# A change to a kernel

A Trainium2 kernel in raw Bass. Each change is traced through the code before it is run; then its result is given, and at the end why.

## The inputs

From the reference program:

~~~python
kernel_name = 'mk_macaron_d1_jaxref_r8_19b785'
_drawn_inputs = setup_inputs
def setup_inputs(seed: int=0):
    np.random.seed(seed)
    _w = jnp.asarray
    def _L0_attn_setup():
        import jax, jax.numpy as jnp
        from jax import lax
        import numpy as np
        D_MODEL, D_INNER, D_STATE, D_CONV, DT_RANK = (128, 256, 16, 4, 64)
        B, L = (2, 128)
        key = jax.random.key(seed)
        ks = jax.random.split(key, 10)
        s = lambda *sh: 1.0 / np.sqrt(sh[0])
        return {'x': jax.random.normal(ks[0], (B, L, D_MODEL), jnp.float32), 'W_in': jax.random.normal(ks[1], (D_MODEL, 2 * D_INNER), jnp.float32) * s(D_MODEL), 'conv_w': jax.random.normal(ks[2], (D_INNER, D_CONV), jnp.float32) * s(D_CONV), 'conv_b': jax.random.normal(ks[3], (D_INNER,), jnp.float32) * 0.1, 'W_x': jax.random.normal(ks[4], (D_INNER, DT_RANK + 2 * D_STATE), jnp.float32) * s(D_INNER), 'W_dt': jax.random.normal(ks[5], (DT_RANK, D_INNER), jnp.float32) * s(DT_RANK), 'b_dt': jax.random.uniform(ks[6], (D_INNER,), jnp.float32, -4.0, -2.0), 'A_log': jnp.log(jnp.broadcast_to(jnp.arange(1, D_STATE + 1, dtype=jnp.float32), (D_INNER, D_STATE))), 'D_param': jnp.ones((D_INNER,), jnp.float32), 'W_out': jax.random.normal(ks[7], (D_INNER, D_MODEL), jnp.float32) * s(D_INNER)}
    _L0_attn_in = _L0_attn_setup()
    def _L0_ffn_setup():
        import jax, jax.numpy as jnp
        import numpy as np
        B, S, H = (2, 128, 128)
        E, F = (8, 512)
        GATE_TEMP = 0.1
        key = jax.random.key(seed)
        ks = jax.random.split(key, 6)
        s_h = 1.0 / np.sqrt(H)
        s_f = 1.0 / np.sqrt(F)
        return {'hidden_states': jax.random.normal(ks[0], (B, S, H), dtype=jnp.float32), 'w_router': jax.random.normal(ks[1], (H, E), dtype=jnp.float32) * s_h, 'w_gating': jax.random.normal(ks[2], (H, E), dtype=jnp.float32) * s_h, 'w_gate': jax.random.normal(ks[3], (E, H, F), dtype=jnp.float32) * s_h, 'w_up': jax.random.normal(ks[4], (E, H, F), dtype=jnp.float32) * s_h, 'w_down': jax.random.normal(ks[5], (E, F, H), dtype=jnp.float32) * s_f}
    _L0_ffn_in = _L0_ffn_setup()
    _d = {'L0_attn_x': _L0_attn_in['x'], 'L0_attn_W_in': _L0_attn_in['W_in'], 'L0_attn_conv_w': _L0_attn_in['conv_w'], 'L0_attn_conv_b': _L0_attn_in['conv_b'], 'L0_attn_W_x': _L0_attn_in['W_x'], 'L0_attn_W_dt': _L0_attn_in['W_dt'], 'L0_attn_b_dt': _L0_attn_in['b_dt'], 'L0_attn_A_log': _L0_attn_in['A_log'], 'L0_attn_D_param': _L0_attn_in['D_param'], 'L0_attn_W_out': _L0_attn_in['W_out'], 'L0_ffn_w_router': _L0_ffn_in['w_router'], 'L0_ffn_w_gating': _L0_ffn_in['w_gating'], 'L0_ffn_w_gate': _L0_ffn_in['w_gate'], 'L0_ffn_w_up': _L0_ffn_in['w_up'], 'L0_ffn_w_down': _L0_ffn_in['w_down']}
    _x0 = _d['L0_attn_x']
    _d['L0_attn_x'] = jax.random.normal(jax.random.fold_in(jax.random.key(seed), 1), (4, 1024, 128), dtype=_x0.dtype)
    del _x0
    return _d
def setup_inputs(seed=0):
    import zlib
    import numpy as np
    out = dict(_drawn_inputs(seed))
    spreads = {'L0_attn_D_param': (1.0, 0.2)}
    factors = {}
    for name, (base, spread) in spreads.items():
        noise = np.random.default_rng([zlib.crc32(name.encode()), seed]).standard_normal(out[name].shape)
        drawn = base * np.exp(spread * noise) if base else spread * noise
        out[name] = jnp.asarray(drawn.astype(out[name].dtype))
    for name, factor in factors.items():
        out[name] = (out[name] * factor).astype(out[name].dtype)
    return out
~~~

## The kernel

This version passes the check below. Parts that the changes do not touch are left out, as marked.

~~~python
from contextlib import ExitStack
import numpy as np
import concourse.bass as bass
from concourse import mybir
ALU = mybir.AluOpType
ACT = mybir.ActivationFunctionType
AX = mybir.AxisListType
F32 = mybir.dt.float32
F32R = mybir.dt.float32r
P = 128
T = 512
NT = 8
SUB = T // P
E = 8
FC = 4
SLOTS = E * FC
NS = 16
RT = 64
LAG = 2
AHEAD = 2
NH = LAG + AHEAD + 2
XR = 5
NA = 3
NG = AHEAD + 1
NB = 4 - NG
HR = 4
YR = 2
BR = 3
WARM = (T, T, T // 2)
EPS_LN = 1e-5
EPS_CW = 1e-9
ORDER = [(0, 0), (0, 1), (0, 2), (0, 3), (1, 0), (0, 4), (1, 1), (0, 5), (1, 2), (0, 6), (0, 7), (1, 3), (1, 4), (1, 5), (1, 6), (1, 7)]
NPOS = len(ORDER)
ENDS = (0, NPOS - 1)
POSITION = {kt: p for p, kt in enumerate(ORDER)}
PREP = 8
LATER = 8
LOADR = 2
LATE = 24
LEAD = 1.4
LAST = 2
FIRST = 2.0
CALM = 1.0
EVERY = 3
SOONER = NS // 2
LATEST = 0.2
SIGNAL = {"pe": .14, "v": .12, "a": .15, "p": .1}
BURST = 2
HURRY = 0
QUICK = [("x2", NT - 1)]
FIRST_BY_VECTOR = (2, 3, 1)
SPARE = 1.0
SUMMED_LATE = 8
SUMMED_LAST = 4.5
TURN_SUMMED = 1.0
LANDED = 5.5
MARGIN = 0.0
SETTLED = 2.0
SUMMED = 10.0
SETS = (32, 33, 34)
STORED = 7.0
LOADED = 8.0
WEIGH = 0.6
TURNS = {0: range(2, 6), 1: range(1, 5), 14: range(3, 8), 15: range(0, 7)}
EASY = 0.4
SPLIT = 2
SPLITS = {0: range(2, 6), 1: range(1, 5), 14: range(3, 8), 15: range(0, 7)}
TURNED = [p * E + e for p in TURNS for e in TURNS[p]]
SPLIT_EXPERTS = [p * E + e for p in SPLITS for e in SPLITS[p]]
TURN_BEGINS = {p * E + TURNS[p][0]: p for p in TURNS}
TURN_ENDS = {p * E + TURNS[p][-1]: p for p in TURNS}
TURN_SUMS = {p * E + TURNS[p][-1]: p for p in TURNS if p == NPOS - 1}
TURNED_SLOTS = {g * FC + c: k * FC + c for k, g in enumerate(SPLIT_EXPERTS) for c in range(FC)}
PAIR = FC // 2
PAIRS = (64,448)
MERGED = [i for i in range(0, NPOS * SLOTS, 2) if PAIRS[0] <= i < PAIRS[1]]
H_DONE = [i + 1 - sum(m < i for m in MERGED) for i in range(NPOS * SLOTS)]
BUFFERED = [g for g in range(NPOS * E) if not (g % E == E - 1 and g // E in ENDS)]
BY_TRANSFER = [g for g in BUFFERED if g not in TURN_BEGINS and g not in TURN_SUMS]
HI_RING = 2
LOW_PAIRS = [i for i in MERGED if i in TURNED_SLOTS]
LOW_DONE = {i: n + 1 - sum(m < i for m in LOW_PAIRS) for i, n in TURNED_SLOTS.items()}
BEGIN_LATER = 3
TURN_LATER = 2
WEIGHED_LATER = {g: BEGIN_LATER if g in TURN_BEGINS else TURN_LATER for g in TURNED if g not in TURN_ENDS}
ROWS = 4.0
def timetable():
    steps = []
    scalar_weighs, scalar_rounds, scalar_splits = set(), set(), set()
    clock = {"pe": 0.0, "v": 0.0, "a": 0.0, "p": 0.0}
    free = [(0.0, b, None) for b in range(NB)]
    def step(*what, after=0.0, **work):
        steps.append(what)
        for e, c in work.items():
            clock[e] = max(clock[e], after) + c
            after = clock[e] + SIGNAL[e]
        return after
    def give(b, sem, value, at):
        free.append((at, b, (sem, value)))
        free.sort(key=lambda f: f[0])
    def until(at):
        while clock["pe"] < at:
            yield False
    def until_v(at):
        while max(clock["v"], clock["pe"]) < at:
            yield False
    def take():
        while not free or free[0][0] > clock["pe"]:
            yield False
        return free.pop(0)[1:]
    ln = {"lock": False}
    xn = {"by": None, "lock": False, "at": 0.0}
    x1, x2, ready, scanned = {}, {}, {}, {}
    prepared = set()
    norms = [0]
    def rows_of_x():
        while xn["lock"] or clock["pe"] < xn["at"]:
            yield False
        xn["lock"] = True
    def norm(b, what):
        while ln["lock"]:
            yield False
        ln["lock"] = True
        q = norms[0]
        norms[0] += 1
        if what[0] == "x":
            yield from until(loaded_x.get(what[1], 0.0))
        yield from rows_of_x()
        yield from calm()
        if q == 0:
            at = step("ln_first", b, after=3.5, v=1.2, a=.2)
            at = step("ln_first_x", b, after=at, v=1.0, a=.5)
            yield "first"
        elif what in QUICK:
            at = step("ln_quick", q, b, xn["by"], what, after=clock["pe"], v=1.5, p=1.2)
            yield from until_v(at)
            at = step("ln_quick_x", q, b, after=at, v=.7, a=.9)
        else:
            at = step("ln_sum", q, b, xn["by"], what, after=clock["pe"], a=1.6)
            yield True
            yield from calm()
            at = step("ln_square", q, b, after=at, a=1.6, p=2.0)
            yield from until(at + .3)
            at = step("ln_x", q, b, after=at, a=1.5)
        ln["lock"] = False
        yield from until(at + 0.7)
        bk = yield from take()
        at = step("ln_t", q, bk, pe=.6)
        xn.update(by=("m_tr", q + 1), lock=False)
        return q, bk[0], at
    def prep(p):
        kind, t = ORDER[p]
        q, b, at = yield from norm(t % XR, ("x", t) if kind == 0 else ("x2", t))
        at = step("p_xh", p, q, b, after=at, a=.52)
        yield from until_v(at + LATEST)
        at = step("p_xl", p, b, after=at, v=.61)
        give(b, "v_xl", p + 1, at)
        inputs.add(p)
        yield "inputs"
        yield from until(at)
        bk = yield from take()
        at = step("p_logits", p, bk, pe=.55, a=1.2)
        give(bk[0], "a_lr", p + 1, at)
        yield "logits"
        yield from until_v(at)
        at = step("p_max", p, bk[0], after=at, v=.65, p=.5)
        yield True
        if p == 0:
            yield from until(at + FIRST)
        yield from calm()
        at = step("p_exp", p, after=at, a=3.0)
        at = step("p_norm", p, after=at, p=2.4)
        yield from until_v(at)
        at = step("p_cw", p, after=at, v=.35)
        if p in TURNS:
            streams["rows"] = weights_rows(p, at)
    def weigh(g):
        if g in TURNED:
            moved = {"p": .9} if g in BY_TRANSFER else {}
            at = step("acc", g, after=clock["pe"] + SIGNAL["pe"], v=.61, **moved)
            weighed_at[g] = at + 5.0
            if g in TURN_SUMS:
                at = step("t_sum", g, after=at, v=.61) + TURN_SUMMED
            elif g in TURN_ENDS:
                at += SUMMED_LATE if g % E < E - 1 else SUMMED_LAST
            if g in TURN_ENDS:
                streams["turn"] = turn_back(TURN_ENDS[g], at)
            return at
        if g % E < E - 1 or g // E not in ENDS:
            if clock["a"] < clock["pe"] + WEIGH:
                scalar_weighs.add(g)
            work = {"a": 1.1} if g in scalar_weighs else {"v": .61}
            at = step("acc", g, after=clock["pe"] + SIGNAL["pe"], **work, p=.9)
            weighed_at[g] = at + 5.0
            return at + (8.0 if g % E == E - 1 else 0.0)
        return step("acc", g, after=clock["pe"] + SIGNAL["pe"], v=.9)
    def weights_rows(p, at):
        yield from until(at + ROWS)
        bk = yield from take()
        at = step("cw_t", p, bk, after=at, pe=.15, a=.3)
        give(bk[0], "a_ct", list(TURNS).index(p) + 1, at)
        step("cw_store", p)
        rows_at[p] = at + 1.0
    def turn_back(p, at):
        yield from until(at)
        while clock["pe"] + .7 < max(weighed_at.values()):
            yield False
        bk = yield from take()
        at = step("t_tr", p, bk, after=at, pe=.5)
        yield from until_v(max(at, max(weighed_at.values())))
        turned_at[p] = at = step("t_add", p, bk[0], after=at, v=.61)
        give(bk[0], "v_at", list(TURNS).index(p) + 1, at)
    def tail(p):
        kind, t = ORDER[p]
        if p * E + E - 1 in TURNED:
            weigh(p * E + E - 1)
        while "turn" in streams:
            yield False
        at = turned_at[p] if p * E + E - 1 in TURNED else weigh(p * E + E - 1)
        if kind == 0:
            x1[t] = at
        else:
            yield from until(at)
            step("out", t)
            stored_out[t] = clock["pe"]
    def before(t):
        haste.add("before")
        q, b, at = yield from norm(t % XR, ("x1", t))
        haste.clear()
        at = step("b_xn", t, q, b, after=at, a=.52)
        yield from until_v(at + LATEST)
        at = step("b_xl", t, q, b, after=at, v=.75)
        give(b, "v_rm", t + 1, at)
        yield from until(at)
        for j in range(2):
            bk = yield from take()
            win_at = step("b_in", t, j, bk, pe=.69, a=1.04)
            give(bk[0], "a_win", 4 * t + j + 1, win_at)
            yield True
        yield from until_v(win_at)
        step("b_halo", t, v=.2)
        for q in range(3):
            for j in range(2):
                at = step("b_conv", t, q, j, v=.67)
                if q != 1:
                    yield True
            if q < 2:
                bk = yield from take()
                give(bk[0], "a_win", 4 * t + q + 3, step("b_in", t, q + 2, bk, pe=.69, a=.52))
                yield True
        yield from until(at - .5)
        for j in range(2):
            at = step("b_silu", t, j, after=at, a=.62)
        yield True
        yield from until(at)
        yield from rows_of_x()
        bk = yield from take()
        at = step("b_x", t, bk, xn["by"], pe=1.75, a=.9)
        step("bc_store", t)
        xn.update(by=("c_bcd", 16 * (t + 1)), lock=False, at=at + 2.0)
        stored.add(t)
        yield from until_v(at + LATEST)
        at = step("b_dtl", t, bk[0], after=at, v=.61)
# ... lines 264 to 271 left out
        at = step("b_soft", t, after=at, a=4.5)
# ... lines 273 to 277 left out
        at = step("b_dx", t, after=at, v=1.2 if t else 2.4)
# ... lines 279 to 291 left out
    def decays(must=False):
        m = decayed[0]
        if m < NT * NS and m // NS in dt_at and m + BURST <= done[0] + NA and (must or (
                dt_at[m // NS] < clock["pe"] + .5 and clock["a"] < clock["pe"] + CALM)):
            at = step("s_da", m, after=dt_at[m // NS], a=2.56 + 1.24 * BURST)
            for k in range(BURST):
                decay_at[m + k] = at
            decayed[0] = m + BURST
    def calm():
        while clock["a"] > clock["pe"] + CALM:
            yield False
    def bc_loads(upto):
        while loaded[0] < upto and loaded[0] // NS in stored:
            step("bc_load", loaded[0])
            loaded[0] += 1
    def scans(t):
        def enter(n):
            step("s_b", t, n, v=1.17)
# ... lines 310 to 313 left out
        for n in range(NS):
# ... lines 315 to 328 left out
            for j in range(2):
                if m < NT * NS - LAST:
                    clock["p"] = max(clock["p"], at, y_at[j]) + .9
                    y_at[j] = clock["p"] + LANDED
            passed[0] = n
# ... lines 334 to 340 left out
    def closing(t):
        yield from until_v(scanned[t])
        at = step("s_yz", t, v=1.17 if t < NT - 1 else 3.5)
        yield True
        yield from until(at)
        bk = yield from take()
        at = step("s_out", t, bk, after=at, pe=1.78)
        put.add(t)
        yield from until_v(at)
        at = step("s_add", t, bk[0], after=at, v=.61)
        give(bk[0], "v_x2", t + 1, at)
        x2[t] = at
    def run(gen):
        for _ in gen:
            clock["pe"] += .2
    streams = {}
    rows_at, turned_at, weighed_at = {}, {}, {}
    asked_x, stored_out, loaded_x = set(), {}, {}
    asked = [0]
    def row_loads():
        while asked[0] < len(TURNED):
            g = TURNED[asked[0]]
            u = BUFFERED.index(g)
            if rows_at.get(g // E, clock["pe"]) >= clock["pe"] or (
                    u >= YR and weighed_at.get(BUFFERED[u - YR], clock["pe"]) >= clock["pe"]):
                break
            step("cw_load", g)
            asked[0] += 1
    begun = {"before": 0, "scans": 0, "closing": 0}
    def advance(k):
        if k not in streams:
            return None
        w = next(streams[k], "end")
        if w == "end":
            del streams[k]
        return w
# ... lines 377 to 390 left out
    def side(but=None):
        mamba_streams()
        for k in ("rows", "turn", "tail", "prep", "closing"):
            while k != but and advance(k) is True:
                pass
        decays()
        turn[0] += 1
        if HURRY and "scans" not in streams and not begun["scans"]:
            advance("before")
        elif "scans" in streams and (haste or turn[0] % (EVERY if passed[0] < SOONER else 1) == 0):
            advance("before")
        fill(clock["pe"] + LEAD + 1.0)
    def fill(at):
        while clock["v"] + SPARE < at:
            mamba_streams()
            if advance("scans") is not True and advance("before") is not True:
                break
    def finish(k, there=lambda: False):
        while k in streams and not there():
            advance(k)
            if k in streams and not there():
                side(k)
                clock["pe"] += .3
# ... lines 414 to 423 left out
    def gate_of(i):
        at = step("first_g", i, after=sil_at.get(i - NG, 0.0), pe=.69)
        sil_at[i] = step("silu", i, after=at, a=.52)
    for i in range(AHEAD):
        gate_of(i)
    streams["prep"] = opening
    total = NPOS * SLOTS
    nd = 0
    hi_at, split_at, u_at = {}, {}, {}
    lows = set()
    def high(i):
        if clock["a"] < h_at[i] + EASY:
            scalar_rounds.add(i)
            hi_at[i] = step("h_hi", i, after=h_at[i], a=.53)
            if i - 1 not in MERGED:
                low(i - 1)
        else:
            if i - 1 not in MERGED:
                low(i - 1)
            hi_at[i] = step("h_hi", i, after=h_at[i], v=.35)
    def low(i):
        if i in hi_at and i not in lows:
            n = 2 if i in LOW_PAIRS else 1
            lows.update(range(i, i + n))
            step("h_lo", i, n, after=hi_at[i + n - 1], v=.07 + .53 * n)
    def split(i):
        if clock["a"] < clock["pe"] + EASY:
            scalar_splits.add(i)
            at = step("wd_hi", i, a=.31)
        else:
            at = step("wd_hi", i, v=.2)
        return at
    def gates(i):
        if i + AHEAD < total and i + AHEAD != FC:
            gate_of(i + AHEAD)
            side()
    def rounds(i):
        if i in TURNED_SLOTS:
            high(i)
        else:
            low(i - 1)
    def ups(i):
# ... lines 466 to 470 left out
        n = 2 if i - 1 in MERGED else 1
        clock["v"] = max(clock["v"], u_at[i], sil_at[i]) + .08 + .53 * n
        steps.append(("h", i + 1 - n, n))
        for k in range(i + 1 - n, i + 1):
# ... lines 475 to 481 left out
    def downs(i):
# ... lines 483 to 520 left out
        if i in SETS:
            step("set", SETS.index(i), v=1.4)
        if r >= LOADR and p + 1 < NPOS and ORDER[p + 1][0] == 0:
            t = ORDER[p + 1][1]
            if t >= XR and t not in asked_x and t - XR in stored_out:
                asked_x.add(t)
                loaded_x[t] = max(clock["pe"], stored_out[t - XR] + STORED) + LOADED
                step("x_load", t)
        if p + 1 < NPOS and r >= (PREP if p != 1 else LATER) and p + 1 not in prepared:
            kind, t = ORDER[p + 1]
            if kind == 1 and r == LATE:
# ... lines 532 to 554 left out
    for i in range(nd, total):
        step("down", i, pe=.9)
    run(tail(NPOS - 1))
    return steps, scalar_weighs, scalar_rounds, scalar_splits
class Waits:
    def __init__(self, engine):
        self.engine, self.passed = engine, {}
    def wait_ge(self, sem, value):
        if self.passed.get(id(sem), 0) < value:
            self.passed[id(sem)] = value
            self.engine.wait_ge(sem, value)
def macaron_program(nc, x, W_in, conv_w, conv_b, W_x, W_dt, b_dt, A_log, D_param, W_out,
                    w_router, w_gating, w_gate, w_up, w_down, const, out):
    xf = x.rearrange("b (t j p) d -> (b t) p j d", t=2, j=SUB)
    of = out.rearrange("b (t j p) d -> (b t) p j d", t=2, j=SUB)
    steps, scalar_weighs, scalar_rounds, scalar_splits = timetable()
    with ExitStack() as ctx:
        def sb(name, shape, dt=F32):
            return ctx.enter_context(nc.sbuf_tensor(name, shape, dt))
        WG = sb("WG", [P, 2, E, T], F32R)
        WU = sb("WU", [P, 2, E, T], F32R)
        WD = sb("WD", [P, E, FC, P])
        WI = sb("WI", [P, 2, T], F32R)
        WX = sb("WX", [P, 2, 96])
        WT = sb("WT", [P, 2, 256], F32R)
        WO = sb("WO", [P, 2, P])
        WR = sb("WR", [P, 16])
        CON = sb("CON", [P, P])
# ... lines 583 to 587 left out
        XT = sb("XT", [P, XR, SUB, P])
        XN = sb("XN", [P, SUB, P])
        WRH = sb("WRH", [P, 2, 32], F32R)
        LR = sb("LR", [P, P])
        LT = sb("LT", [P, SUB, 32])
        XH = sb("XH", [P, 2, 2, T], F32R)
        YE = sb("YE", [P, YR, SUB, P])
        at_hb = nc.sbuf_base
        HB = sb("HB", [P, NH, T])
        HL = nc.alloc_sbuf_tensor_at("HL", [P, NH, T], F32R, offset=at_hb)
        HI = sb("HI", [P, HI_RING, T], F32R)
        WDS = sb("WDS", [P, 2, 2, PAIR, P], F32R)
        AT = sb("AT", [P, T])
        CWD = nc.dram_tensor("CWD", [len(TURNS), SUB * E, P], F32).ap()
# ... lines 602 to 616 left out
        CW = sb("CW", [P, 2, SUB, E])
        sm = sb("sm", [P, SUB])
        BCD = nc.dram_tensor("BCD", [2, 2, NS, T], F32).ap()
        RM = sb("RM", [P, 2, T], F32R)
        DTI = RM[:, 1, :]
        BC = XN[:, :, :].rearrange("p j d -> p (j d)")
        BCB = sb("BCB", [P, BR, 2, T])
        XS = sb("XS", [P, 2, 2, T + 4])
        HT = sb("HT", [P, 2, 3])
        SZ = sb("SZ", [P, 2, 2, T])
        Y = sb("Y", [P, 2, 2, T])
        DX = sb("DX", [P, 2, 2, T + 1])
        DA = sb("DA", [P, NA, 2, T + 1])
        HS = sb("HS", [P, HR, 2, T + 8])
        car = sb("car", [P, 2, NS])
        PS = ctx.enter_context(nc.psum_tensor("PS", [P, 8, T], F32))
        ident = CON[:, 0:P]
        S = {}
        for n in ("c_small c_con c_wr c_acc c_y0 c_y1 c_bcd c_dt o_x init w_hi w_lo dv "
                  "m_ct m_at a_ct a_hh v_hh a_wd v_wh v_hl v_wd v_ts v_at c_ct c_cw0 c_cw1 c_cw2 m_g m_u m_dn m_tr m_lg m_win m_wx m_wt m_wo m_end v_end "
                  "a_ye a_sil a_sum a_mean a_sq a_xn a_car a_lr a_xh a_exp a_neg a_rmh a_win a_tap a_yc a_dbl a_abs a_relu a_sexp a_soft a_yd a_da "
                  "v_h v_mx v_norm v_cw v_ye v_mset v_rm v_halo v_cv v_bc v_db v_sc v_hc v_yz v_x2 v_dt v_dx v_y v_wr v_lt v_xl v_ve v_nm v_xn "
                  "c_x0b m_tr0 v_mv a_sd v_x0 v_xh p_ve s_rs p_nm p_sub p_sm pl").split():
            S[n] = ctx.enter_context(nc.semaphore(n))
        for b in range(BR):
            S[f"c_bc{b}"] = ctx.enter_context(nc.semaphore(f"c_bc{b}"))
        for t in range(NT):
            S[f"c_x{t}"] = ctx.enter_context(nc.semaphore(f"c_x{t}"))
        for e in range(E):
            for k in "gud":
                S[f"c_w{k}{e}"] = ctx.enter_context(nc.semaphore(f"c_w{k}{e}"))
        NSMALL = 13
        def f32(ap):
            return ap.bitcast(F32)
        def bank(b):
            return PS[:, NG + 4 + b, :]
        stI = DA[:, 0, 0, 0:T]
        stT = DA[:, 0, 1, 192:448]
        def stage(e, k):
            return (HS[:, 0, k, 0:T], HS[:, 1, k, 0:T], HS[:, 2, k, 0:T], DX[:, 1, k, 0:T])[e % 4]
        def gate(i):
            return PS[:, i % NG, :]
        def up(i):
            return PS[:, NG + i % 2, :]
        def expert(g):
            return PS[:, NG + 2 + g % 2, :].rearrange("p (j d) -> p j d", j=SUB)
        LAST_EXPERT = NPOS * E - 1
        CUT = SUB - 1
        def part(g, j):
            if g == LAST_EXPERT and j >= CUT:
                return PS[:, (NPOS * SLOTS - 3) % NG, (j - CUT) * P:(j - CUT + 1) * P]
            return expert(g)[:, j, :]
        def first_half(b, h):
            return (bank(b) if h == 0 else up(1))[:, 0:T // 2]
        def turned(g):
            return PS[:, NG + 2 + g % 2, :]
        def buffer(g):
            return YE[:, BUFFERED.index(g) % YR, :, :]
        def flat(ap):
            return ap.rearrange("p j d -> p (j d)")
        def added_ahead(p):
            added_back = steps.index([s for s in steps if s[0] == "t_add" and s[1] == p][0])
            return sum(s[0] == "acc" and s[1] in BY_TRANSFER for s in steps[:added_back])
        def turned_back(p):
            return sum(k <= p for k in TURNS)
        def rows_loads(g):
            same = [k for k in TURNED if k <= g and (BUFFERED.index(k) - BUFFERED.index(g)) % YR == 0]
            return f"c_cw{BUFFERED.index(g) % YR}", 16 * len(same)
        def wait_high(eng, i):
            by_scalar = i in scalar_rounds
            same = [k for k in TURNED_SLOTS if k <= i and (k in scalar_rounds) == by_scalar]
            eng.wait_ge(S["a_hh" if by_scalar else "v_hh"], len(same))
        def wait_weights_high(eng, i):
            by_scalar = i in scalar_splits
            same = [k for k in TURNED_SLOTS if k <= i and k % PAIR == 0 and (k in scalar_splits) == by_scalar]
            eng.wait_ge(S["a_wd" if by_scalar else "v_wh"], len(same))
        def pair(i):
            return TURNED_SLOTS[i] // PAIR
        def wait_high_free(eng, i):
            n = TURNED_SLOTS[i]
            if n >= HI_RING:
                eng.wait_ge(S["m_dn"], [k for k in TURNED_SLOTS if TURNED_SLOTS[k] == n - HI_RING][0] + 1)
        def wait_weights_free(eng, i):
            n = TURNED_SLOTS[i]
            if n >= 2 * PAIR:
                eng.wait_ge(S["m_dn"], [k for k in TURNED_SLOTS if TURNED_SLOTS[k] == n - PAIR - 1][0] + 1)
        def added(g):
            return sum(k < g for k in BY_TRANSFER)
        def wait_weighed(eng, g):
            scalar = sum(k <= g for k in scalar_weighs)
            if g in scalar_weighs:
                eng.wait_ge(S["a_ye"], scalar)
            else:
                eng.wait_ge(S["v_ye"], g + 1 - scalar)
        def wait_position(eng, p):
            if p * E + E - 1 in TURNED:
                eng.wait_ge(S["v_at"], turned_back(p))
            elif p in ENDS:
                wait_weighed(eng, p * E + E - 1)
            else:
                eng.wait_ge(S["c_acc"], 16 * added(p * E + E))
                if p in TURNS:
                    eng.wait_ge(S["v_at"], turned_back(p))
        def wait_buffer(eng, g):
            u = BUFFERED.index(g)
            if u < YR:
                return
            last = BUFFERED[u - YR]
            if last in BY_TRANSFER:
                eng.wait_ge(S["c_acc"], 16 * added(last + 1))
            else:
                wait_weighed(eng, last)
        def carried(m):
            t, n = divmod(m, NS)
            return t // 2 * NS + n + 1
        def wait_count(eng, at):
            if at is not None:
                eng.wait_ge(S[at[0]], at[1])
        def wait_x(eng, what):
            kind, t = what
            if kind == "x":
                eng.wait_ge(S[f"c_x{t}"], 16)
            elif kind == "x1":
                wait_position(eng, POSITION[0, t])
            else:
                eng.wait_ge(S["v_x2"], t + 1)
        block = ctx.enter_context(nc.Block())
        @block.sync
        def _(sy):
            wt = Waits(sy)
            def w_load(e):
                if e >= 4:
                    wt.wait_ge(S["w_lo"], 2 * (e - 4) + 1)
                sy.dma_start(stage(e, 0), w_gate[e]).then_inc(S[f"c_wg{e}"], 16)
                if e >= 4:
                    wt.wait_ge(S["w_lo"], 2 * (e - 4) + 2)
                sy.dma_start(stage(e, 1), w_up[e]).then_inc(S[f"c_wu{e}"], 16)
                sy.dma_start(WD[:, e, :, :], w_down[e].rearrange("(c p) n -> p c n", p=P)).then_inc(S[f"c_wd{e}"], 16)
            sy.dma_start(XT[:, 0, 0:2, :], xf[0][:, 0:2, :]).then_inc(S["c_x0"], 16)
            sy.dma_start(XT[:, 0, 2:4, :], xf[0][:, 2:4, :]).then_inc(S["c_x0b"], 16)
            sy.dma_start(stage(0, 0), w_gate[0]).then_inc(S["c_wg0"], 16)
            sy.dma_start(CON[:, :], const).then_inc(S["c_con"], 16)
            sy.dma_start(stage(0, 1), w_up[0]).then_inc(S["c_wu0"], 16)
            sy.dma_start(WR[:, 0:E], w_router).then_inc(S["c_wr"], 16)
            sy.dma_start(WR[:, E:2 * E], w_gating).then_inc(S["c_wr"], 16)
            sy.dma_start(WD[:, 0, :, :], w_down[0].rearrange("(c p) n -> p c n", p=P)).then_inc(S["c_wd0"], 16)
            for e in range(4):
                if e:
                    w_load(e)
                sy.dma_start(XT[:, e + 1, :, :], xf[e + 1]).then_inc(S[f"c_x{e + 1}"], 16)
            nout = 0
            for s in steps:
                if s[0] == "w_load":
                    w_load(s[1])
                elif s[0] == "small_load":
                    for dst, src in ((stI, W_in), (WX[:, :, :], W_x.rearrange("(k p) n -> p k n", p=P)),
                                     (stT[0:RT, :], W_dt), (stT[RT:2 * RT, :], W_dt),
                                     (WO[:, :, :], W_out.rearrange("(k p) n -> p k n", p=P)),
                                     (cw_t[:, :, :], conv_w.rearrange("(k p) n -> p k n", p=P)),
                                     (aneg[:, :, :], A_log.rearrange("(k p) n -> p k n", p=P))):
                        sy.dma_start(dst, src).then_inc(S["c_small"], 16)
                    for dst, v in ((cb_t, conv_b), (bdt_t, b_dt), (d_t, D_param)):
                        for k in range(2):
                            sy.dma_start(dst[:, k:k + 1], v.rearrange("(k p o) -> k p o", p=P, o=1)[k]).then_inc(S["c_small"], 16)
                elif s[0] == "bc_store":
                    t = s[1]
                    if t >= 2:
                        wt.wait_ge(S["v_hc"], (t - 1) * NS)
                    wt.wait_ge(S["a_dbl"], 2 * t + 2)
                    sy.dma_start(BCD[t % 2].rearrange("k n l -> (k n) l"), BC[RT:96, :]).then_inc(S["c_bcd"], 16)
                elif s[0] == "bc_load":
                    m = s[1]
                    t, n = divmod(m, NS)
                    wt.wait_ge(S["c_bcd"], 16 * (t + 1))
                    if m >= BR:
                        wt.wait_ge(S["v_hc"], m - BR + 1)
                    sy.dma_start(BCB[:, m % BR, :, :], BCD[t % 2, :, n:n + 1, :].rearrange("k n l -> n k l").broadcast_to([P, 2, T])
                                 ).then_inc(S[f"c_bc{m % BR}"], 16)
                elif s[0] == "cw_store":
                    k = turned_back(s[1]) - 1
                    wt.wait_ge(S["a_ct"], k + 1)
                    sy.dma_start(CWD[k], LR[0:SUB * E, :]).then_inc(S["c_ct"], 16)
                elif s[0] == "cw_load":
                    g = s[1]
                    k = turned_back(g // E) - 1
# ... lines 802 to 810 left out
                elif s[0] == "out":
                    t = s[1]
                    if nout:
                        wt.wait_ge(S["o_x"], 16 * nout)
                    if POSITION[1, t] < NPOS - 1:
                        wait_position(wt, POSITION[1, t])
                        sy.dma_start(of[t], XT[:, t % XR, :, :]).then_inc(S["o_x"], 16)
# ... lines 818 to 825 left out
        def _(pe):
            wt = Waits(pe)
            quick = {}
            def three(o, w, m, low, sem):
                pe.matmul(o, w[0], m[0], start=True, stop=False)
                pe.matmul(o, w[1], m[0], start=False, stop=False)
                wt.wait_ge(S[low[0]], low[1])
                pe.matmul(o, w[0], m[1], start=False, stop=True).then_inc(S[sem], 1)
            def idle_product(n=T):
                pe.matmul(PS[:, NG + 3, 0:n], eps[:, 0:1].broadcast_to([P, P]), eps[:, 0:1].broadcast_to([P, n]), start=True, stop=True)
# ... lines 836 to 842 left out
            for s in steps:
# ... lines 844 to 886 left out
                        pe.matmul(gate(i), WG[:, 1, 0, i * P:(i + 1) * P], XH[:, 0, 0, :], start=False, stop=True).then_inc(S["m_g"], 1)
                elif k == "first_g":
                    i = s[1]
                    p, r = divmod(i, SLOTS)
                    e, c = divmod(r, FC)
                    wt.wait_ge(S["w_lo"], 2 * e + 1)
                    wt.wait_ge(S["a_xh"], p + 1)
                    if i >= NG:
                        wt.wait_ge(S["a_sil"], i - NG + 1)
                    cols = slice(c * P, (c + 1) * P)
                    three(gate(i), (WG[:, 0, e, cols], WG[:, 1, e, cols]), (XH[:, p % 2, 0, :], XH[:, p % 2, 1, :]),
                          ("v_xl", p + 1), "m_g")
                elif k == "first":
                    i = s[1]
                    p, r = divmod(i, SLOTS)
                    e, c = divmod(r, FC)
                    wt.wait_ge(S["w_lo"], 2 * e + 2)
                    wt.wait_ge(S["a_xh"], p + 1)
                    if i >= 2:
                        wt.wait_ge(S["v_h"], H_DONE[i - 2])
                    cols = slice(c * P, (c + 1) * P)
                    three(up(i), (WU[:, 0, e, cols], WU[:, 1, e, cols]), (XH[:, p % 2, 0, :], XH[:, p % 2, 1, :]),
                          ("v_xl", p + 1), "m_u")
                elif k == "down":
                    i = s[1]
                    p, r = divmod(i, SLOTS)
                    e, c = divmod(r, FC)
                    g = p * E + e
                    if c == 0 and g >= 2:
                        wait_weighed(wt, g - 2)
                    wt.wait_ge(S[f"c_wd{e}"], 16)
                    wt.wait_ge(S["v_h"], H_DONE[i])
                    if g in TURNED and i not in TURNED_SLOTS:
                        pe.matmul(turned(g), WD[:, e, c, :], HB[:, i % NH, :], start=c == 0, stop=c == FC - 1).then_inc(S["m_dn"], 1)
                        continue
                    if g in TURNED:
                        W = WDS[:, pair(i) % 2]
                        first = i // PAIR * PAIR
                        high = HI[:, TURNED_SLOTS[i] % HI_RING, :]
                        wait_weights_high(wt, first)
                        wait_high(wt, i)
                        pe.matmul(turned(g), W[:, 0, c % PAIR, :], high, start=c == 0, stop=False)
                        wt.wait_ge(S["v_wd"], pair(i) + 1)
                        pe.matmul(turned(g), W[:, 1, c % PAIR, :], high, start=False, stop=False)
                        wt.wait_ge(S["v_hl"], LOW_DONE[i])
                        pe.matmul(turned(g), W[:, 0, c % PAIR, :], HL[:, i % NH, :], start=False, stop=c == FC - 1).then_inc(S["m_dn"], 1)
                        continue
                    if g < LAST_EXPERT:
                        for j in range(SUB):
                            z = pe.matmul(part(g, j), HB[:, i % NH, j * P:(j + 1) * P], WD[:, e, c, :],
                                          start=c == 0 and j == 0, stop=c == FC - 1 and j == SUB - 1)
                        z.then_inc(S["m_dn"], 1)
                        continue
                    wt.wait_ge(S["a_sil"], NPOS * SLOTS - 2)
                    for j in range(CUT):
                        z = pe.matmul(part(g, j), HB[:, i % NH, j * P:(j + 1) * P], WD[:, e, c, :],
                                      start=c == 0 and j == 0, stop=c == FC - 1 and j == CUT - 1)
                    if c == FC - 1:
                        z.then_inc(S["m_end"], 1)
                        for k in range(FC):
                            for j in range(CUT, SUB):
                                z = pe.matmul(part(g, j), HB[:, (i - c + k) % NH, j * P:(j + 1) * P], WD[:, e, k, :],
                                              start=k == 0 and j == CUT, stop=k == FC - 1 and j == SUB - 1)
                        z.then_inc(S["m_end"], 1)
                elif k == "cw_t":
                    _, p, (b, at) = s
                    wait_count(wt, at)
                    wt.wait_ge(S["v_cw"], p + 1)
                    pe.transpose(bank(b)[0:SUB * E, 0:P], CW[:, p % 2, :, :].rearrange("p j e -> p (j e)"), ident).then_inc(S["m_ct"], 1)
                elif k == "t_tr":
                    _, p, (b, at) = s
                    wait_count(wt, at)
                    g = p * E + TURNS[p][-1]
                    if g in TURN_SUMS:
                        wt.wait_ge(S["v_ts"], 1)
                    else:
                        wt.wait_ge(S["c_acc"], 16 * added(g + 1))
                    for j in range(SUB):
                        z = pe.transpose(bank(b)[:, j * P:(j + 1) * P], AT[:, j * P:(j + 1) * P], ident)
                    z.then_inc(S["m_at"], 1)
                elif k == "b_in":
                    _, t, j, (b, at) = s
                    wait_count(wt, at)
                    wt.wait_ge(S["a_rmh"], t + 1)
                    wt.wait_ge(S["v_mset"], 1)
                    cols = slice(j * P, (j + 1) * P)
                    three(bank(b), (WI[:, 0, cols], WI[:, 1, cols]), (RM[:, 0, :], RM[:, 1, :]), ("v_rm", t + 1), "m_win")
                elif k == "b_x":
                    _, t, (b, at), by = s
                    wait_count(wt, at)
                    wt.wait_ge(S["a_yc"], 2 * t + 2)
                    for j in range(2):
                        z = pe.matmul(bank(b)[0:96, :], WX[:, j, :], Y[:, t % 2, j, :], start=j == 0, stop=j == 1)
                    z.then_inc(S["m_wx"], 1)
                elif k == "b_dt":
                    _, t, j, (b, at) = s
                    wait_count(wt, at)
                    wt.wait_ge(S["a_dbl"], 2 * t + 1)
                    wt.wait_ge(S["v_bc"], t + 1)
                    pe.matmul(bank(b), WT[:, 0, j * P:(j + 1) * P], DTI, start=True, stop=False)
                    pe.matmul(bank(b), WT[:, 1, j * P:(j + 1) * P], DTI, start=False, stop=True).then_inc(S["m_wt"], 1)
                elif k == "s_out":
                    _, t, (b, at) = s
                    wait_count(wt, at)
                    wt.wait_ge(S["v_yz"], t + 1)
                    for j in range(SUB):
                        for c in range(2):
                            z = pe.matmul(bank(b)[:, j * P:(j + 1) * P], Y[:, t % 2, c, j * P:(j + 1) * P], WO[:, c, :],
                                          start=c == 0, stop=c == 1)
                    z.then_inc(S["m_wo"], 1)
        @block.vector
        def _(v):
            wt = Waits(v)
            quick = 0
            v.memset(eps[:, 0:1], EPS_LN).then_inc(S["init"], 1)
            v.memset(mhalf[:, :], -0.5).then_inc(S["init"], 1)
            v.memset(DA[:, :, :, T], 1.0).then_inc(S["init"], 1)
            v.memset(DX[:, :, :, T], 0.0).then_inc(S["init"], 1)
            dv = 0
            def own(z):
                nonlocal dv
                z.then_inc(S["dv"], 1)
                dv += 1
            for s in steps:
                k = s[0]
                if k == "ln_first":
                    b = s[1]
                    wt.wait_ge(S["c_x0"], 16)
                    for j in range(SUB):
                        if j == 2:
                            wt.wait_ge(S["c_x0b"], 16)
                        z = v.bn_stats(stats[:, j, :], XT[:, b, j, :])
                        if j % 2:
                            own(z)
                        if j == 2:
                            wt.wait_ge(S["dv"], 1)
                            for k in range(2):
                                v.bn_aggr(mv[:, k, :], stats[:, k, :])
                    wt.wait_ge(S["dv"], dv)
                    for j in range(2, SUB):
                        z = v.bn_aggr(mv[:, j, :], stats[:, j, :])
                    z.then_inc(S["v_mv"], 1)
                elif k == "ln_first_x":
                    b = s[1]
                    wt.wait_ge(S["a_sd"], 1)
                    v.reciprocal(rs[:, :], ve[:, :]).then_inc(S["s_rs"], 1)
                    wt.wait_ge(S["s_rs"], 1)
                    wt.wait_ge(S["v_mv"], 1)
                    v.scalar_tensor_tensor(out=nm[:, :], in0=mv[:, :, 0], scalar=-1.0, in1=rs[:, :], op0=ALU.mult,
# ... lines 1036 to 1079 left out
                elif k == "p_max":
# ... lines 1081 to 1087 left out
                    wt.wait_ge(S["dv"], dv)
                    v.tensor_reduce(mx[:, :, :], LT[:, :, 0:16].rearrange("p j (g e) -> p j g e", g=2), AX.X, ALU.max
                                    ).then_inc(S["v_mx"], 1)
                elif k == "p_cw":
# ... lines 1092 to 1097 left out
                elif k == "acc" and s[1] in TURNED:
# ... lines 1099 to 1101 left out
                    wt.wait_ge(S[sem], loads)
                    if g in TURN_BEGINS and g // E > list(TURNS)[0]:
                        wt.wait_ge(S["m_at"], turned_back(g // E) - 1)
                    to = AT[:, :] if g in TURN_BEGINS else flat(buffer(g))
                    v.tensor_tensor(to, turned(g), flat(buffer(g)), ALU.mult).then_inc(S["v_ye"], 1)
                elif k == "t_sum":
                    g = s[1]
                    wait_weighed(wt, g)
                    wt.wait_ge(S["c_acc"], 16 * added(g))
                    v.tensor_tensor(AT[:, :], AT[:, :], flat(buffer(g)), ALU.add).then_inc(S["v_ts"], 1)
                elif k == "t_add":
                    _, p, b = s
                    X = flat(XT[:, ORDER[p][1] % XR, :, :])
# ... lines 1115 to 1141 left out
                elif k == "acc" and s[1] not in scalar_weighs:
                    g = s[1]
                    p, e = divmod(g, E)
                    last = g == LAST_EXPERT
                    if not last:
                        wt.wait_ge(S["m_dn"], FC * (g + 1))
                    wt.wait_ge(S["v_cw"], p + 1)
                    if e == E - 1 and p in ENDS:
                        wt.wait_ge(S["c_acc"], 16 * added(g))
                        if p in TURNS:
                            wt.wait_ge(S["v_at"], turned_back(p))
                        for j in range(SUB):
                            if last:
                                wt.wait_ge(S["m_end"], 1 + (j >= CUT))
                            X = XT[:, ORDER[p][1] % XR, j, :]
                            z = v.scalar_tensor_tensor(out=X, in0=part(g, j), scalar=CW[:, p % 2, j, e:e + 1], in1=X,
                                                       op0=ALU.mult, op1=ALU.add)
                            if last:
                                z.then_inc(S["v_end"], 1)
                        if not last:
                            z.then_inc(S["v_ye"], 1)
                    else:
# ... lines 1164 to 1166 left out
                elif k == "h":
                    _, i, n = s
                    H = HB[:, i % NH:i % NH + n, :]
# ... lines 1170 to 1172 left out
                elif k == "w_split":
                    e = s[1]
                    for kk in s[2]:
                        W = (WG, WU)[kk]
# ... lines 1177 to 1260 left out
                elif k == "s_scan":
# ... lines 1262 to 1268 left out
                    H = HS[:, m % HR, j, 0:w]
                    v.tensor_tensor_scan(H, DA[:, m % NA, j, 0:w], H, car[:, j, n:n + 1] if t % 2 else 0.0,
                                         ALU.mult, ALU.add).then_inc(S["v_sc"], 1)
                elif k == "s_hc":
                    _, t, n = s
                    m = t * NS + n
                    H = HS[:, m % HR, :, 0:T]
# ... lines 1276 to 1292 left out
                elif k == "s_add":
                    _, t, b = s
                    X = XT[:, t % XR, :, :].rearrange("p j d -> p (j d)")
# ... lines 1296 to 1298 left out
        def _(a):
            wt = Waits(a)
            quick = 0
            for s in steps:
                k = s[0]
                if k == "w_split":
                    e = s[1]
                    for kk in s[2]:
                        W = (WG, WU)[kk]
# ... lines 1308 to 1360 left out
                elif k == "p_logits":
                    _, p, (b, at) = s
                    wt.wait_ge(S["m_lg"], p + 1)
                    if p:
                        wt.wait_ge(S["v_lt"], p)
                    if p - 1 in TURNS:
                        wt.wait_ge(S["c_ct"], 16 * turned_back(p - 1))
                    rows = bank(b)[0:32, :].rearrange("p (j q c) -> p q j c", j=SUB, q=SUB)
# ... lines 1369 to 1485 left out
        def _(gp):
# ... lines 1487 to 1489 left out
            def own(z):
                nonlocal pl
                z.then_inc(S["pl"], 1)
                pl += 1
            def after_own():
                wt.wait_ge(S["pl"], pl)
            for s in steps:
# ... lines 1497 to 1537 left out
                elif k == "acc":
# ... lines 1539 to 1544 left out
                    if n:
                        wt.wait_ge(S["c_acc"], 16 * n)
                    if p in TURNS and e > TURNS[p][-1] and n >= added_ahead(p):
                        wt.wait_ge(S["v_at"], turned_back(p))
                    to = AT[:, :].rearrange("p (j d) -> p j d", j=SUB) if g in TURNED else XT[:, ORDER[p][1] % XR, :, :]
# ... lines 1550 to 1567 left out
_INS = ['L0_attn_x', 'L0_attn_W_in', 'L0_attn_conv_w', 'L0_attn_conv_b', 'L0_attn_W_x', 'L0_attn_W_dt', 'L0_attn_b_dt',
        'L0_attn_A_log', 'L0_attn_D_param', 'L0_attn_W_out', 'L0_ffn_w_router', 'L0_ffn_w_gating', 'L0_ffn_w_gate',
        'L0_ffn_w_up', 'L0_ffn_w_down']
def _constants():
    return np.eye(P, dtype=np.float32)
def kernel(**inputs):
# ... lines 1574 to 1577 left out
    for name in _INS:
        a = np.ascontiguousarray(inputs[name])
        arrays[f"in_{name}_dram"] = a
        args.append(nc.dram_tensor(f"in_{name}_dram", a.shape, mybir.dt.from_np(a.dtype), kind="ExternalInput").ap())
    c = _constants()
    arrays["in_const_dram"] = c
    args.append(nc.dram_tensor("in_const_dram", c.shape, F32, kind="ExternalInput").ap())
    args.append(nc.dram_tensor("out_0_dram", (4, 1024, P), F32, kind="ExternalOutput").ap())
# ... lines 1586 to 1589 left out
~~~

## The check

Each version is built for the chip and then run in the instruction-level simulator with its race detector on. The run must end, and the outputs must be finite and agree with the reference within bounds. A version can fail by a data race, a semaphore race, a deadlock, NaN or inf, wrong values, a read of memory that it has not written, or a refusal by the build. The simulator fills memory that was never written with NaN and refuses most reads of bytes that still belong to an earlier tile.

## Change 1, to the kernel above

~~~diff
--- before.py
+++ after.py
@@ -53,6 +53,7 @@
 SUMMED_LATE = 8
 SUMMED_LAST = 4.5
 TURN_SUMMED = 1.0
+LANDS = 0.5
 LANDED = 5.5
 MARGIN = 0.0
 SETTLED = 2.0
@@ -61,18 +62,19 @@
 STORED = 7.0
 LOADED = 8.0
 WEIGH = 0.6
-TURNS = {0: range(2, 6), 1: range(1, 5), 14: range(3, 8), 15: range(0, 7)}
-EASY = 0.4
+TURNS = {0: range(2, 6), 1: range(1, 5), 14: range(4, 8), 15: range(0, 7)}
+EASY = 0.8
 SPLIT = 2
-SPLITS = {0: range(2, 6), 1: range(1, 5), 14: range(3, 8), 15: range(0, 7)}
+SPLITS = {0: range(2, 6), 1: range(1, 5), 14: range(4, 8), 15: range(0, 7)}
 TURNED = [p * E + e for p in TURNS for e in TURNS[p]]
 SPLIT_EXPERTS = [p * E + e for p in SPLITS for e in SPLITS[p]]
 TURN_BEGINS = {p * E + TURNS[p][0]: p for p in TURNS}
 TURN_ENDS = {p * E + TURNS[p][-1]: p for p in TURNS}
-TURN_SUMS = {p * E + TURNS[p][-1]: p for p in TURNS if p == NPOS - 1}
+SUMMING = (NPOS - 2, NPOS - 1)
+TURN_SUMS = {p * E + TURNS[p][-1]: p for p in TURNS if p in SUMMING}
 TURNED_SLOTS = {g * FC + c: k * FC + c for k, g in enumerate(SPLIT_EXPERTS) for c in range(FC)}
 PAIR = FC // 2
-PAIRS = (64,448)
+PAIRS = (64,416)
 MERGED = [i for i in range(0, NPOS * SLOTS, 2) if PAIRS[0] <= i < PAIRS[1]]
 H_DONE = [i + 1 - sum(m < i for m in MERGED) for i in range(NPOS * SLOTS)]
 BUFFERED = [g for g in range(NPOS * E) if not (g % E == E - 1 and g // E in ENDS)]
@@ -180,7 +182,7 @@
             at = step("acc", g, after=clock["pe"] + SIGNAL["pe"], v=.61, **moved)
             weighed_at[g] = at + 5.0
             if g in TURN_SUMS:
-                at = step("t_sum", g, after=at, v=.61) + TURN_SUMMED
+                at = step("t_sum", g, after=max(at, weighed_at[g - 1] - LANDS), v=.61) + TURN_SUMMED
             elif g in TURN_ENDS:
                 at += SUMMED_LATE if g % E < E - 1 else SUMMED_LAST
             if g in TURN_ENDS:
@@ -958,7 +960,7 @@
                     wait_count(wt, at)
                     g = p * E + TURNS[p][-1]
                     if g in TURN_SUMS:
-                        wt.wait_ge(S["v_ts"], 1)
+                        wt.wait_ge(S["v_ts"], sum(k <= g for k in TURN_SUMS))
                     else:
                         wt.wait_ge(S["c_acc"], 16 * added(g + 1))
                     for j in range(SUB):
~~~

### Trace

1. The hunks in order.
 - A new constant `LANDS = 0.5`, used only by `timetable()`.
 - `TURNS[14]` and `SPLITS[14]` become `range(4, 8)`, so expert 115 is no longer turned. `EASY` becomes 0.8.
 - `SUMMING = (14, 15)`, so `TURN_SUMS` gains 14·8+7 = 119 beside 126. This alters `BY_TRANSFER`, the buffers of `YE`, `AT`, `c_acc` and `v_ts`.
 - `PAIRS = (64,416)`, so slots 416 to 447 (position 13) are no longer merged. This alters `MERGED` and `H_DONE`.
 - The `t_sum` step gets a later model time, from `weighed_at[g - 1] - LANDS`.
 - `t_tr` waits for a counted `v_ts` in place of 1.

2. `LANDS` and `EASY`. Is either read by an engine program? `EASY` decides whether `high` and `split` go to the scalar or the vector engine. `wait_high` and `wait_weights_high` count over the same sets (`scalar_rounds`, `scalar_splits`), so their waits follow the choice. `weighed_at[g - 1]` needs 118 and 125 weighed first: `WEIGHED_LATER` gives both 2 slots, so each is weighed before its successor, four slots on. There is no missing key on the printed lines.

3. `TURNS[14] = range(4, 8)`. Position 14 turns 116, 117, 118, 119. The begin is 116 and the end is 119. `TURNED_SLOTS` and `SPLIT_EXPERTS` are derived together: 4+4+4+7 = 19 experts and 76 slots. Both count from the same lists. `list(TURNS).index` is unchanged, so `CWD` keeps four planes.

 Expert 115 becomes an ordinary product. PE now uses the `part(g, j)` branch with `WD`, and 115 stays in `BY_TRANSFER`, going to `XT` instead of `AT`. The gpsimd destination is chosen by `g in TURNED`, so it follows.

4. `AT` at the new begin. `acc` of 116 writes `AT` after `wt.wait_ge(S["m_at"], turned_back(g // E) - 1)`, that is 3 − 1 = 2, which covers the transposes of positions 0 and 1. `acc` of 120 waits for `m_at` 3, the transposes of position 14. Both of these reuse cases of `AT` are ordered against the PE reads.

5. `PAIRS`. With 416 even, the last merged pair is (414, 415). `H_DONE[415]` = 416 − 176 = 240 and `H_DONE[416]` = 417 − 176 = 241. `ups` emits `n = 2` only after a member of `MERGED`, so slot 416 is a single and adds one to `v_h`. The counts meet. Part of `ups` and the body of `h` are left out. `LOW_PAIRS` was empty before (turned slots lie below 64 or at 448 and above) and is empty now.

6. `v_ts`. The vector increments it once for 119 and once for 126, in that order. `sum(k <= g for k in TURN_SUMS)` is 1 for position 14 and 2 for position 15. The old constant 1 would have let the last transpose through early; the new count closes that.

7. Is `AT` complete when position 14 is transposed? `t_sum` of 119 runs `wait_weighed(wt, g)` and `wt.wait_ge(S["c_acc"], 16 * added(g))`. `added(119)` counts every transfer below 119, so 117 and 118 have landed in `AT`. It then reads `AT` and `buffer(119)` and raises `v_ts`. The PE read follows `v_ts` 1. Ordered.

8. Who reuses `buffer(119)`, and when? `BUFFERED` drops only 7 and 127, so above 7 the index is g − 1. 119 has index 118, slot 118 % 2 = 0 of `YE`. The next owner of slot 0 has index 120, which is expert 121. It is turned (`TURNS[15]` holds experts 120 to 126), so its first write is the `cw_load` DMA from the sync queue.

 `wait_buffer(eng, 121)`: `u` = 120, `last = BUFFERED[118]` = 119. Formerly 119 was in `BY_TRANSFER`, and the wait was `c_acc` at `16 * added(120)`, which came after the transfer had read the buffer. Now 119 is in `TURN_SUMS`, so the branch is `wait_weighed(eng, last)`.

9. What does `wait_weighed(119)` prove? It waits for `v_ye` at 120 less the scalar count, raised by `v.tensor_tensor(to, turned(g), flat(buffer(g)), ALU.mult).then_inc(S["v_ye"], 1)`. For 119 that instruction writes its product back into `buffer(119)`. The reader of that product is the next instruction, `v.tensor_tensor(AT[:, :], AT[:, :], flat(buffer(g)), ALU.add)`, which raises only `v_ts`.

 So the wait is met when the product is written, before it is consumed. For a begin such as 116 the same branch is sound, because its `acc` reads the buffer and writes `AT`. For 126, the only summed expert before, no later buffer exists (index 127 would be past the list). 119 is the first summed expert with a successor.

10. Does another wait on the sync queue order the load of 121 after `t_sum` 119? The lines of `cw_load` after `k = turned_back(g // E) - 1` are left out, so whether they wait for more than `wait_buffer` gives cannot be read. The weights' own chain (`v_cw`, `a_ct`, `c_ct` for position 15) is prepared from slot 8 of position 14 on and does not involve `t_sum`. The load of 120 waits for transfers below 119, which `t_sum` also waits for; that does not place `t_sum` first. The printed sync waits name no `v_ts`.

11. Could `out` of position 14 stand ahead of it in the queue? It waits for `v_at` 3, which follows `t_sum`. `row_loads` lets 121 go once the PE clock passes `weighed_at[119]`, the weigh's end plus 5.0. `turn_back` holds `t_add` to that same time and adds .61 and a signal, and `tail` issues `out` only after that. The load can therefore be listed before `out`; the call of `row_loads` is not printed, so this is likely rather than certain.

 The 5.0 in the model is no semaphore. If `t_sum` is late, for example on `c_acc`, the DMA is already free to write. The Trainium skill describes engines as independent, synchronized only by semaphores, and unsynced access to shared memory as a real hazard.

12. Other readers of slot 0: `acc` of 121 waits for its `c_cw0` count and comes after `acc` of 120, whose wait for `m_at` 3 follows `v_ts` 1 of `t_sum` 119, so it adds no hazard. `added_ahead(14)` still finds its `t_add`; no gpsimd expert lies beyond 7.

13. Weighing. Counts for `v_ts`, `v_h`, `m_at` and the split ring close. The open place is `YE` slot 0: the DMA of expert 121's weights against the vector's read in `t_sum` 119, with `wait_buffer` ordering it only behind the preceding multiply. The forecast is a data race, with some doubt left by the omitted `cw_load` lines and the queue place of `out`.

Verdict before the run: it fails with a data race (chance of passing: 24 in 100).

### Result

The version failed with a data race.

~~~text
RaceCondition: Single-core race (core 0)
READ(YE) without proper synchronization with prior op WRITE(YE) that updates c_cw0 to 112, but this READ only waited on c_cw0 >= 96. The prior op is SDMA packets on HWDGE queue of SP (qSPDynamicHW) engines 0,1,2,3,4,5,6,7,8,9,10,11,12,13,14,15 (#208 on engine 0).
Prior Instruction I-443 :  SP DMACopy wait:S[v_ye]>=85 out=[dt.float32@YE_set:[[1024, 128], [128, 4], [1, 128]]] in=[dt.float32@CWD_set+12416:[[0, 128], [1024, 4], [1, 128]]] queue=qSPDynamicHW mode=Copy oob_is_err=True cce_op=AluOpType.bypass single_packet=False ant_dge_precooked=True  update:S[c_cw0]+=16
Current Instruction I-10561 : DVE TensorTensor wait:S[c_acc]>=1840 out=[dt.float32@AT_set:[[512, 128], [1, 512]]] in=[dt.float32@AT_set:[[512, 128], [1, 512]], dt.float32@YE_set:[[1024, 128], [1, 512]]] op=AluOpType.add  update:S[v_ts]++1
~~~

## Trying a fix

Step 9 found it. `c_cw0` reaches 112 at its seventh load, expert 121's; 96 is expert 119's. The DMA's own wait, `v_ye` 85, is the multiply. The `ADD` reading YE raises `v_ts`, so `wait_buffer` must count that for every summed owner.

~~~diff
--- before.py
+++ after.py
@@ -725,5 +725,7 @@
                 return
             last = BUFFERED[u - YR]
-            if last in BY_TRANSFER:
+            if last in TURN_SUMS:
+                eng.wait_ge(S["v_ts"], sum(k <= last for k in TURN_SUMS))
+            elif last in BY_TRANSFER:
                 eng.wait_ge(S["c_acc"], 16 * added(last + 1))
             else:
~~~

The load of 121 now waits for `v_ts` 1, raised by the last reader of `buffer(119)`, which itself waited for the multiply. The second increment of `v_ts` follows `m_at` 3, so the count is safe. `t_sum` 119 needs `c_acc` 1840, from transfers below 119, none of which needs this load, so a deadlock is unlikely. No buffer follows 126. What remains is a fault in left-out lines hidden by this race. Chance of passing: 88 in 100.

The patched version passed the check.

The run confirms that the load of 121 had to follow `t_sum` 119; the patched version was not run on a chip. The patch cures the fault: the new `v_ts` wait comes from the reader itself. It keeps every part of the change. The printed code shows no other place to mend, since 126 has no later buffer. No hunk was tested alone.

## Why change 1 failed

The deciding rule comes from the code: a reuse wait must follow the last reader of the buffer, not its last writer. Before the change 119 was transferred, so 121 waited on `c_acc` at `16 * added(last + 1)`, after the transfer had read the buffer.

The race could also occur on a chip: by the Trainium skill's architecture overview engines synchronize only through semaphores, so the load can replace the product with 121's weights before the add (not run).

The trace in hindsight. The forecast was right, by the real cause, and step 9 decided it. Step 8's slot and owner recount correctly, as do 240 and 241 in step 5. Step 3 is false in "stays in `BY_TRANSFER`": before, 115 was a `TURN_BEGINS` member (14·8+3) and so outside `BY_TRANSFER`; it joins now, while 116 leaves. That did not touch the finding. Step 11's example "for example on `c_acc`" is wrong too: by `wait_buffer` the load of 120, ahead of 121's on the sync queue, waits for `c_acc` at 16·`added(119)`, the same count as `t_sum`, so a late `c_acc` holds both; what was missing is an order between them after that count. Step 10 left open the unseen `cw_load` lines, and step 11 the queue place of `out`. The message settles both, since it counts the read as unordered, and the patched version passed with the one wait added in `wait_buffer`, which shows that the load does go through it.

To carry over. When a buffer's last reader moves to another instruction, as when a summing step replaces a transfer, check that the reuse wait of the buffer's next owner is ordered after that new reader, by the reader's own semaphore or by one raised after it. A semaphore of the earlier write does not give that order.
